# A change to a kernel

A Trainium2 kernel in Tile for eight cores. Each change is traced through the code before it is run; then its result is given, and at the end why.

## The inputs

From the reference program:

~~~python
kernel_name = 'mk_seq_preln_d1_jaxref_r4_fa48b6'
_drawn_inputs = setup_float32
def setup_float32(seed: int=0):
    np.random.seed(seed)
    _w = jnp.asarray
    def _L0_attn_setup():
        import jax, jax.numpy as jnp
        import numpy as np
        H = 16
        W = 128
        NEG = -1000000000.0
        key = jax.random.key(0)
        k1, k2 = jax.random.split(key)
        x = jax.random.normal(k1, (4, 1024, 256), dtype=jnp.float32)
        w_qkv = jax.random.normal(k2, (256, 768), dtype=jnp.float32) * 0.02
        return {'x': x, 'w_qkv': w_qkv}
    _L0_attn_in = _L0_attn_setup()
    def _L0_ffn_setup():
        import jax, jax.numpy as jnp
        import numpy as np
        ALPHA = 1.702
        LIMIT = 7.0
        K = 2
        key = jax.random.key(0)
        ks = jax.random.split(key, 4)
        B, S, H, E, I = (1, 256, 256, 8, 256)
        return {'hidden_states': jax.random.normal(ks[0], (B, S, H), jnp.float32), 'router_weight': jax.random.normal(ks[1], (E, H), jnp.float32), 'router_bias': jnp.zeros((E,), jnp.float32), 'gate_up_proj': jax.random.normal(ks[2], (E, H, 2 * I), jnp.float32) * 0.02, 'gate_up_bias': jnp.zeros((E, 2 * I), jnp.float32), 'down_proj': jax.random.normal(ks[3], (E, I, H), jnp.float32) * 0.02, 'down_bias': jnp.zeros((E, H), jnp.float32)}
    _L0_ffn_in = _L0_ffn_setup()
    _d = {'L0_attn_x': _L0_attn_in['x'], 'L0_attn_w_qkv': _L0_attn_in['w_qkv'], 'L0_ffn_router_weight': _L0_ffn_in['router_weight'], 'L0_ffn_router_bias': _L0_ffn_in['router_bias'], 'L0_ffn_gate_up_proj': _L0_ffn_in['gate_up_proj'], 'L0_ffn_gate_up_bias': _L0_ffn_in['gate_up_bias'], 'L0_ffn_down_proj': _L0_ffn_in['down_proj'], 'L0_ffn_down_bias': _L0_ffn_in['down_bias']}
    _x0 = _d['L0_attn_x']
    _d['L0_attn_x'] = jax.random.normal(jax.random.fold_in(jax.random.key(0), 1), (32, 512, 256), dtype=_x0.dtype)
    del _x0
    return _d
def setup_float32(seed=0):
    import zlib
    import numpy as np
    out = dict(_drawn_inputs(seed))
    spreads = {'L0_ffn_router_bias': (0.0, 2.0),
     'L0_ffn_gate_up_bias': (0.0, 0.439),
     'L0_ffn_down_bias': (0.0, 0.1)}
    factors = {'L0_attn_w_qkv': 2.871}
    for name, (base, spread) in spreads.items():
        noise = np.random.default_rng([zlib.crc32(name.encode()), seed]).standard_normal(out[name].shape)
        drawn = base * np.exp(spread * noise) if base else spread * noise
        out[name] = jnp.asarray(drawn.astype(out[name].dtype))
    for name, factor in factors.items():
        out[name] = (out[name] * factor).astype(out[name].dtype)
    return out
def setup_inputs():
    return {k: jnp.asarray(v).astype(jnp.bfloat16) for k, v in setup_float32(0).items()}
~~~

## The kernel

This version passes the check below.

~~~python
import math
import ml_dtypes
import numpy as np
from concourse import bass, mybir
from concourse.libnrt import PhysicalAddress
from concourse.replica_groups import get_dma_mask_from_physical, logical_to_physical_core_id
BF = mybir.dt.bfloat16
FP16 = mybir.dt.float16
F32 = mybir.dt.float32
I32 = mybir.dt.int32
U32 = mybir.dt.uint32
U16 = mybir.dt.uint16
ACT = mybir.ActivationFunctionType
OP = mybir.AluOpType
AX = mybir.AxisListType
POOL = mybir.EngineType.Pool
NSEQ = 4
L = 512
NT = L // 128
D = 256
H = 16
NE = 8
BLOCKS = [[0, 1], [2, 3]]
NB = len(BLOCKS)
TS = 128
GT = 4
MAXB = max(len(b) for b in BLOCKS)
EPS = 1e-5
ALPHA = 1.702
LIMIT = 7.0
def input_shard_spec():
    return {}
def _consts():
    p = np.arange(128)
    row2 = np.zeros((128, 128))
    row2[0] = 2
    spread = np.zeros((128, 8, 128))
    for c in range(8):
        spread[c * 16 + p % 16, c, p] = 1
    groups = {
        "b": (np.float32, {
            "ident": np.eye(128),
            "upper": p[:, None] < p[None, :],
            "ones": np.ones((128, 128)),
            "row2": row2,
            "iota": np.tile(p, (128, 1)),
            "iota8": np.tile(np.arange(8), (128, 1)),
        }),
        "h": (np.float32, {"spread": spread.reshape(128, 1024)}),
        "f": (np.float32, {
            "par": np.stack([(p // 16) % 2 == 0, (p // 16) % 2 == 1], 1),
            "iota8f": np.tile(np.arange(8), (128, 1)),
            "tstart": np.tile(np.arange(2 * MAXB * NT + NE - 1) * TS, (128, 1)),
            "tok2": 2 * (np.arange(MAXB * NT)[None, :] * 128 + p[:, None]),
        }),
    }
    res = {}
    for g, (_, c) in groups.items():
        off, o = {}, 0
        for k, v in c.items():
            off[k] = (o, v.shape[1])
            o += v.shape[1]
        res[g] = off, np.ascontiguousarray(np.concatenate([np.asarray(v, np.float32) for v in c.values()], 1))
    return res
def _phys(logical):
    return PhysicalAddress.from_phys(logical_to_physical_core_id(logical))
def kernel(tc, ins, outs):
    from contextlib import ExitStack
    nc = tc.nc
    x_in, w_in = ins["L0_attn_x"], ins["L0_attn_w_qkv"]
    rw_in, rb_in = ins["L0_ffn_router_weight"], ins["L0_ffn_router_bias"]
    gu_in, gub_in = ins["L0_ffn_gate_up_proj"], ins["L0_ffn_gate_up_bias"]
    dn_in, dnb_in = ins["L0_ffn_down_proj"], ins["L0_ffn_down_bias"]
    out = outs[0]
    es = ExitStack()
    with es:
        P = lambda name, bufs=1: es.enter_context(tc.sbuf_pool(name=name, bufs=bufs))
        cpool = P("consts")
        pers = P("pers")
        seqp = P("seq", 2)
        small = P("small", 4)
        moe = P("moe", 3)
        xgp = P("xgp", 6)
        blk = P("blk", 1)
        ps_m = es.enter_context(tc.psum_pool(name="ps_m", bufs=3))
        es_att = ExitStack()
        expp = es_att.enter_context(tc.sbuf_pool(name="exp", bufs=15))
        ps_sc = es_att.enter_context(tc.psum_pool(name="ps_sc", bufs=2))
        ps_av = es_att.enter_context(tc.psum_pool(name="ps_av", bufs=1))
        pid = nc.sync.partition_id()
        xs = [pers.tile([128, NT, D], BF, name=f"x{s}") for s in range(NSEQ)]
        def load_x(s):
            nc.sync.dma_start(
                out=xs[s][:],
                in_=x_in[bass.ds(pid * NSEQ + s, 1)].rearrange("o (t p) d -> p (o t) d", p=128),
            )
        load_x(0)
        cst = {}
        tables = _consts()
        def load_consts(g, dt, np_dt):
            off, table = tables[g]
            src = nc.inline_tensor(table.astype(np_dt))
            t = cpool.tile([128, table.shape[1]], dt, name=f"c_{g}")
            nc.scalar.dma_start(out=t[:], in_=src[:, :])
            for k, (o, n) in off.items():
                cst[k] = t[:, o : o + n]
        load_consts("b", BF, ml_dtypes.bfloat16)
        load_consts("f", F32, np.float32)
        wqkv = cpool.tile([128, 2, 768], BF, name="wqkv")
        nc.scalar.dma_start(out=wqkv[:], in_=w_in[:, :].rearrange("(k p) f -> p k f", p=128))
        ident, par, upper, ones, row2 = (cst[k] for k in ("ident", "par", "upper", "ones", "row2"))
        mhalf = cpool.tile([128, NT, 1], F32, name="mhalf")
        nc.gpsimd.memset(mhalf[:], -0.5)
        for s in range(1, NSEQ):
            load_x(s)
        vaug = [pers.tile([128, H, 17], BF, name=f"vaug{i}") for i in range(NSEQ * NT)]
        wall = cpool.tile([128, NE, 1536], BF, name="wall")
        wgu = wall[:, :, 0:1024].rearrange("p e (k f) -> p e k f", k=2)
        wdn = wall[:, :, 1024:1536].rearrange("p e (k f) -> p e k f", k=2)
        dnb = cpool.tile([128, NE, D], BF, name="dnb")
        rwT = cpool.tile([128, 2, NE], BF, name="rwT")
        def load_router():
            rw = cpool.tile([128, D], BF, name="rw")
            nc.gpsimd.memset(rw[:], 0.0)
            nc.sync.dma_start(out=rw[0:NE], in_=rw_in[:, :])
            rlast = cpool.tile([128, 1], F32, name="rlast")
            nc.vector.tensor_copy(out=rlast[:], in_=rw[:, 255:256])
            nc.vector.tensor_scalar(out=rw[:], in0=rw[:], scalar1=rlast[:], scalar2=None, op0=OP.subtract)
            nc.sync.dma_start(out=rw[0:NE, 255:256], in_=rb_in[:].rearrange("(e o) -> e o", o=1))
            pt = ps_m.tile([128, 2, 128], BF, name="pt_rw", tag="m")
            for k in range(2):
                nc.tensor.transpose(pt[:, k], rw[:, k * 128 : (k + 1) * 128], ident)
            nc.vector.tensor_copy(out=rwT[:], in_=pt[:, :, 0:NE])
        def load_experts():
            load_consts("h", FP16, np.float16)
            for k in range(2):
                rows = slice(k * 128, (k + 1) * 128)
                nc.sync.dma_start(out=wgu[:, :, k], in_=gu_in[:, rows, :].rearrange("e p f -> p e f"))
                nc.sync.dma_start(out=wdn[:, :, k], in_=dn_in[:, rows, :].rearrange("e p f -> p e f"))
            gub = cpool.tile([NE, 512], BF, name="gub")
            nc.sync.dma_start(out=gub[:], in_=gub_in[:, :])
            nc.gpsimd.tensor_scalar(out=gub[:, 256:512], in0=gub[:, 256:512], scalar1=1.0, scalar2=None, op0=OP.add)
            for e in range(NE):
                wlast = moe.tile([128, 1, 512], BF, name="wlast")
                nc.sync.dma_start(out=wlast[:], in_=gu_in[e : e + 1, 255:256, :].rearrange("e o f -> o e f").to_broadcast([128, 1, 512]))
                nc.gpsimd.tensor_tensor(
                    out=wgu[:, e], in0=wgu[:, e], in1=wlast[:].to_broadcast([128, 2, 512]), op=OP.subtract
                )
            nc.sync.dma_start(out=wgu[127:128, :, 1, :], in_=gub[:])
            nc.gpsimd.memset(dnb[:], 0.0)
            nc.sync.dma_start(out=dnb[0:1], in_=dnb_in[:, :].rearrange("(o e) f -> o e f", o=1))
        x1 = xs
        x2T = [pers.tile([128, len(q) * L, 2], BF, name=f"x2T{b}") for b, q in enumerate(BLOCKS)]
        recs = pers.tile([128, NSEQ * NT, H], F32, name="recs")
        logits = [blk.tile([128, len(q) * NT, NE], F32, name=f"logits{b}") for b, q in enumerate(BLOCKS)]
        obuf = xs
        stage = [nc.dram_tensor(f"stage{s}", [128, 7, NT, D], BF)[:, :, :, :] for s in range(2)]
        stage += [pers.tile([128, 7, NT, D], BF, name=f"stage{s}") for s in range(2, NSEQ)]
        def layernorm(src, dst):
            st = small.tile([128, NT, 6], F32, name="st")
            mv = small.tile([128, NT, 2], F32, name="mv")
            for t in range(NT):
                nc.vector.bn_stats(out=st[:, t], in_=src[:, t])
            for t in range(NT):
                nc.vector.bn_aggr(out=mv[:, t], in_=st[:, t])
            rs = small.tile([128, NT, 1], F32, name="rs")
            ve = small.tile([128, NT, 1], F32, name="ve")
            nc.vector.tensor_scalar(out=ve[:], in0=mv[:, :, 1:2], scalar1=EPS, scalar2=None, op0=OP.add)
            nc.gpsimd.tensor_tensor(out=rs[:], in0=ve[:], in1=mhalf[:], op=OP.pow)
            for t in range(NT):
                nc.vector.tensor_scalar(
                    out=dst[:, t], in0=src[:, t], scalar1=mv[:, t, 0:1], scalar2=rs[:, t],
                    op0=OP.subtract, op1=OP.mult,
                )
        pre = {}
        def pre_attn(s):
            xh = seqp.tile([128, NT, D], BF, name="xh")
            layernorm(xs[s], xh)
            pt = ps_m.tile([128, 2, L], BF, name="pt", tag="m")
            for k in range(2):
                for t in range(NT):
                    nc.tensor.transpose(pt[:, k, t * 128 : (t + 1) * 128], xh[:, t, k * 128 : (k + 1) * 128], ident)
            xT = seqp.tile([128, 2, L], BF, name="xT")
            nc.vector.tensor_copy(out=xT[:], in_=pt[:])
            kT = seqp.tile([128, 2, L], BF, name="kT")
            qe = seqp.tile([128, 2, 2, L], BF, name="qe")
            for f in range(2):
                pk = ps_m.tile([128, L], F32, name="pk", tag="m")
                for k in range(2):
                    nc.tensor.matmul(pk[:], wqkv[:, k, 256 + f * 128 : 256 + (f + 1) * 128], xT[:, k], start=k == 0, stop=k == 1)
                nc.vector.tensor_copy(out=kT[:, f], in_=pk[:])
                pq = ps_m.tile([128, L], F32, name="pq", tag="m")
                for k in range(2):
                    nc.tensor.matmul(pq[:], wqkv[:, k, f * 128 : (f + 1) * 128], xT[:, k], start=k == 0, stop=k == 1)
                for r in range(2):
                    nc.vector.tensor_scalar(out=qe[:, f, r], in0=pq[:], scalar1=par[:, r : r + 1], scalar2=None, op0=OP.mult)
            for t in range(NT):
                nc.gpsimd.memset(vaug[s * NT + t][:, :, 16:17], 1.0)
                pv = ps_m.tile([128, D], F32, name="pv", tag="m")
                for k in range(2):
                    nc.tensor.matmul(pv[:], xT[:, k, t * 128 : (t + 1) * 128], wqkv[:, k, 512:768], start=k == 0, stop=k == 1)
                nc.vector.tensor_copy(
                    out=vaug[s * NT + t][:, :, 0:16], in_=pv[:].rearrange("p (h e) -> p h e", h=H)
                )
            pre[s] = (kT, qe)
        def q_range(kb):
            return max(kb - 1, 0), min(kb + 2, NT)
        def attn(s):
            kT, qe = pre.pop(s)
            ex = {}
            pa = {}
            def av(n, f, r):
                if (f, r) == (0, 0):
                    pa[n] = ps_av.tile([128, H, 17], F32, name="pa")
                kbs = [kb for kb in range(NT) if abs(kb - n) <= 1]
                for j in range(4):
                    h = f * 8 + 2 * j + r
                    for i, kb in enumerate(kbs):
                        c = (n - q_range(kb)[0]) * 128
                        nc.tensor.matmul(
                            pa[n][:, h, :], ex[kb, f, r][:, j, c : c + 128], vaug[s * NT + kb][:, h, :],
                            start=i == 0, stop=i == len(kbs) - 1,
                        )
                if (f, r) == (1, 1):
                    g = s * NT + n
                    nc.vector.reciprocal(out=recs[:, g, :], in_=pa[n][:, :, 16])
                    at = small.tile([128, H, 16], BF, name="at")
                    nc.vector.tensor_tensor(
                        out=at[:], in0=pa[n][:, :, 0:16], in1=recs[:, g, :].unsqueeze(2).to_broadcast([128, H, 16]), op=OP.mult
                    )
                    nc.vector.tensor_tensor(
                        out=x1[s][:, n], in0=xs[s][:, n], in1=at[:].rearrange("p h e -> p (h e)"), op=OP.add
                    )
            def scores(kb, f, r):
                a, b = q_range(kb)
                n = (b - a) * 128
                et = expp.tile([128, 4, 384], BF, name="et")
                ex[kb, f, r] = et
                for jp in range(2):
                    sc = ps_sc.tile([128, 2, 512], F32, name="sc")
                    for i in range(2):
                        j = jp * 2 + i
                        nc.tensor.matmul(
                            sc[:, i, 0:n], kT[32 * j : 32 * j + 32, f, kb * 128 : (kb + 1) * 128],
                            qe[32 * j : 32 * j + 32, f, r, a * 128 : b * 128], start=True, stop=True,
                        )
                    nc.scalar.activation(
                        out=et[:, jp * 2 : jp * 2 + 2, 0:n], in_=sc[:, :, 0:n], func=ACT.Exp, scale=0.25
                    )
            todo = []
            for kb in range(NT):
                for f in range(2):
                    for r in range(2):
                        with tc.high_priority():
                            scores(kb, f, r)
                        if todo:
                            av(*todo.pop(0))
                        if kb > 0:
                            todo.append((kb - 1, f, r))
                        yield
            todo += [(NT - 1, f, r) for f in range(2) for r in range(2)]
            for one in todo:
                av(*one)
        def post(s):
            b, sb = next((b, q.index(s)) for b, q in enumerate(BLOCKS) if s in q)
            xh = seqp.tile([128, NT, D], BF, name="xh")
            layernorm(x1[s], xh)
            nc.gpsimd.memset(xh[:, :, 255:256], 1.0)
            pt = ps_m.tile([128, 2, L], BF, name="pt", tag="m")
            for k in range(2):
                for t in range(NT):
                    nc.tensor.transpose(pt[:, k, t * 128 : (t + 1) * 128], xh[:, t, k * 128 : (k + 1) * 128], ident)
            nc.vector.tensor_copy(
                out=x2T[b][:, sb * L : (sb + 1) * L, :], in_=pt[:].rearrange("p k t -> p t k")
            )
            pl = ps_m.tile([128, NT, NE], F32, name="pl", tag="m")
            for t in range(NT):
                for k in range(2):
                    o = sb * L + t * 128
                    nc.tensor.matmul(pl[:, t, :], x2T[b][:, o : o + 128, k], rwT[:, k, :], start=k == 0, stop=k == 1)
            nc.vector.tensor_copy(out=logits[b][:, sb * NT : (sb + 1) * NT, :], in_=pl[:])
        V = nc.vector
        def sizes(b):
            ntb = len(BLOCKS[b]) * NT
            ntiles = 2 * ntb * 128 // TS + NE - 1
            return ntb, ntiles, -(-ntiles // GT) * GT
        def route(b):
            NTB, NTILES, NTILES_G = sizes(b)
            lg = logits[b]
            vals = blk.tile([128, NTB, 8], F32, name=f"vals{b}")
            idx = blk.tile([128, NTB, 8], U32, name=f"idx{b}")
            for t in range(NTB):
                V.max(out=vals[:, t], in_=lg[:, t])
                V.max_index(out=idx[:, t], in_max=vals[:, t], in_values=lg[:, t])
            ev = blk.tile([128, NTB, 8], F32, name=f"ev{b}")
            V.tensor_tensor(out=ev[:], in0=vals[:], in1=vals[:, :, 0:1].to_broadcast([128, NTB, 8]), op=OP.subtract)
            nc.scalar.activation(out=ev[:], in_=ev[:], func=ACT.Exp)
            sm = blk.tile([128, NTB], F32, name=f"sm{b}")
            V.reduce_sum(out=sm[:], in_=ev[:], axis=AX.X)
            V.reciprocal(out=sm[:], in_=sm[:])
            pw = blk.tile([128, 2, NTB], F32, name=f"pw{b}")
            V.scalar_tensor_tensor(
                out=pw[:].rearrange("p k t -> p t k"), in0=ev[:, :, 0:2], scalar=0.5, in1=sm[:].unsqueeze(2).to_broadcast([128, NTB, 2]),
                op0=OP.mult, op1=OP.mult,
            )
            m12 = blk.tile([128, 2, NTB, NE], F32, name=f"m12{b}")
            for k in range(2):
                V.tensor_tensor(
                    out=m12[:, k], in0=idx[:, :, k : k + 1].to_broadcast([128, NTB, NE]),
                    in1=cst["iota8f"].unsqueeze(1).to_broadcast([128, NTB, NE]), op=OP.is_equal,
                )
            mm = blk.tile([128, NTB, NE], BF, name=f"mm{b}")
            V.tensor_tensor(out=mm[:], in0=m12[:, 0], in1=m12[:, 1], op=OP.add)
            pr = ps_m.tile([128, NTB + 1, NE], F32, name="pr", tag="m")
            nc.tensor.matmul(pr[:, 0:NTB, :], upper, mm[:], start=True, stop=False, skip_group_check=True)
            for i in range(NTB):
                nc.tensor.matmul(
                    pr[:, i + 1 :, :], ones, mm[:, i : i + 1, :].to_broadcast([128, NTB - i, NE]),
                    start=False, stop=i == NTB - 1, skip_group_check=True,
                )
            ci = blk.tile([128, NE], I32, name=f"ci{b}")
            V.tensor_scalar(out=ci[:], in0=pr[:, NTB, :], scalar1=float(TS - 1), scalar2=None, op0=OP.add)
            sh = int(math.log2(TS))
            V.tensor_scalar(out=ci[:], in0=ci[:], scalar1=sh, scalar2=sh, op0=OP.arith_shift_right, op1=OP.logical_shift_left)
            cf = blk.tile([128, NE], F32, name=f"cf{b}")
            V.tensor_copy(out=cf[:], in_=ci[:])
            end = blk.tile([128, NE], F32, name=f"end{b}")
            zero8 = blk.tile([128, NE], F32, name=f"zero8{b}")
            nc.gpsimd.memset(zero8[:], 0.0)
            V.tensor_tensor_scan(out=end[:], data0=cf[:], data1=zero8[:], initial=0.0, op0=OP.add, op1=OP.add)
            beg = blk.tile([128, NE], F32, name=f"beg{b}")
            V.tensor_tensor(out=beg[:], in0=end[:], in1=cf[:], op=OP.subtract)
            rk = blk.tile([128, NTB, NE], F32, name=f"rk{b}")
            V.tensor_tensor(out=rk[:], in0=pr[:, 0:NTB, :], in1=beg[:].unsqueeze(1).to_broadcast([128, NTB, NE]), op=OP.add)
            sl = blk.tile([128, 2, NTB, NE], F32, name=f"sl{b}")
            for k in range(2):
                V.tensor_tensor(out=sl[:, k], in0=m12[:, k], in1=rk[:], op=OP.mult)
            slot = blk.tile([128, 2 * NTB], F32, name=f"slot{b}")
            V.reduce_sum(out=slot[:], in_=sl[:].rearrange("p k t e -> p (k t) e"), axis=AX.X)
            cmp = blk.tile([1, NTILES, NE], F32, name=f"cmp{b}")
            V.tensor_tensor(
                out=cmp[:], in0=cst["tstart"][0:1, 0:NTILES].unsqueeze(2).to_broadcast([1, NTILES, NE]),
                in1=end[0:1, :].unsqueeze(1).to_broadcast([1, NTILES, NE]), op=OP.is_ge,
            )
            te = blk.tile([1, NTILES], F32, name=f"te{b}")
            V.reduce_sum(out=te[:], in_=cmp[:], axis=AX.X)
            tei = blk.tile([1, NTILES], I32, name=f"tei{b}")
            V.tensor_scalar(out=tei[:], in0=te[:], scalar1=float(NE - 1), scalar2=None, op0=OP.min)
            sloti = blk.tile([128, 2 * NTB], I32, name=f"sloti{b}")
            V.tensor_copy(out=sloti[:], in_=slot[:])
            rt = blk.tile([128, 2, 2 * NTB], I32, name=f"rt{b}")
            V.tensor_scalar(out=rt[:, 0], in0=sloti[:], scalar1=TS - 1, scalar2=None, op0=OP.bitwise_and)
            V.tensor_scalar(out=rt[:, 1], in0=sloti[:], scalar1=sh, scalar2=None, op0=OP.arith_shift_right)
            rtf = blk.tile([128, 2, 2 * NTB], BF, name=f"rtf{b}")
            V.tensor_copy(out=rtf[:], in_=rt[:])
            ohr = blk.tile([128, 2 * NTB, TS], FP16, name=f"ohr{b}")
            V.tensor_tensor(
                out=ohr[:], in0=rtf[:, 0].unsqueeze(2).to_broadcast([128, 2 * NTB, TS]),
                in1=cst["iota"].unsqueeze(1).to_broadcast([128, 2 * NTB, TS]), op=OP.is_equal,
            )
            oht = blk.tile([128, 2 * NTB, NTILES_G], FP16, name=f"oht{b}")
            V.tensor_tensor(
                out=oht[:], in0=rtf[:, 1].unsqueeze(2).to_broadcast([128, 2 * NTB, NTILES_G]),
                in1=cst["iota"][:, 0:NTILES_G].unsqueeze(1).to_broadcast([128, 2 * NTB, NTILES_G]), op=OP.is_equal,
            )
            rhs = blk.tile([128, 2 * NTB, 2, NTILES_G], FP16, name=f"rhs{b}")
            V.tensor_tensor(
                out=rhs[:, :, 0].rearrange("p (k t) n -> p k t n", k=2), in0=oht[:].rearrange("p (k t) n -> p k t n", k=2),
                in1=cst["tok2"][:, 0:NTB].unsqueeze(1).unsqueeze(3).to_broadcast([128, 2, NTB, NTILES_G]), op=OP.mult,
            )
            V.tensor_tensor(
                out=rhs[:, :, 1], in0=oht[:],
                in1=pw[:].rearrange("p k t -> p (k t)").unsqueeze(2).to_broadcast([128, 2 * NTB, NTILES_G]), op=OP.mult,
            )
            pi = ps_m.tile([128, 2, NTILES_G], F32, name="pi", tag="m")
            for q in range(2 * NTB):
                nc.tensor.matmul(pi[:], ohr[:, q], rhs[:, q], start=q == 0, stop=q == 2 * NTB - 1)
            tokh = blk.tile([128, NTILES_G], FP16, name=f"tokh{b}")
            V.tensor_copy(out=tokh[:], in_=pi[:, 0])
            pslot = blk.tile([128, NTILES_G], F32, name=f"pslot{b}")
            V.tensor_copy(out=pslot[:], in_=pi[:, 1])
            pgi = ps_m.tile([128, 8, NTILES_G], F32, name="pgi", tag="m")
            for c in range(8):
                nc.tensor.matmul(pgi[:, c], cst["spread"][:, c * 128 : (c + 1) * 128], tokh[:], start=True, stop=True)
            gi = blk.tile([128, NTILES_G * TS // 16], U16, name=f"gi{b}")
            V.tensor_copy(out=gi[:].rearrange("p (t c) -> p c t", c=8), in_=pgi[:])
            return tei, sloti, pslot, gi
        def experts(b, r):
            tei, sloti, pslot, gi = r
            NTB, NTILES, NTILES_G = sizes(b)
            yd = nc.dram_tensor(f"y_slots{b}", [NTILES * TS, D], BF)
            xg = {}
            wflat = wall[:].rearrange("p e f -> p (e f)")
            bflat = dnb[:].rearrange("p e f -> p (e f)")
            def gate_up(j):
                g, gj = divmod(j, GT)
                if gj == 0:
                    xg[g] = xgp.tile([128, GT * TS, 2], BF, name="xg")
                    nc.gpsimd.indirect_copy(
                        out=xg[g][:], data=x2T[b][:],
                        idxs=gi[:, g * GT * TS // 16 : (g + 1) * GT * TS // 16], i_know_this_is_slow=True,
                    )
                e = nc.tensor.value_load(tei[0:1, j : j + 1], min_val=0, max_val=NE - 1)
                pg = ps_pg.tile([128, 512], F32, name="pg")
                for k in range(2):
                    nc.tensor.matmul(
                        pg[:], xg[g][:, gj * TS : (gj + 1) * TS, k], wflat[:, bass.ds(e * 1536 + k * 512, 512)],
                        start=k == 0, stop=k == 1,
                    )
                gate, up = pg[:, 0:256], pg[:, 256:512]
                th = moe.tile([128, D], BF, name="th")
                nc.scalar.activation(out=th[:], in_=gate, func=ACT.Tanh, scale=ALPHA / 2)
                uc = moe.tile([128, D], BF, name="uc")
                V.tensor_scalar(out=uc[:], in0=up, scalar1=1.0 - LIMIT, scalar2=1.0 + LIMIT, op0=OP.max, op1=OP.min)
                V.scalar_tensor_tensor(out=uc[:], in0=gate, scalar=LIMIT, in1=uc[:], op0=OP.min, op1=OP.mult)
                ac = moe.tile([128, 2, 128], BF, name="ac")
                V.scalar_tensor_tensor(
                    out=ac[:].rearrange("p c t -> p (c t)"), in0=th[:], scalar=1.0, in1=uc[:], op0=OP.add, op1=OP.mult
                )
                return e, ac
            def transpose(e, ac):
                pt = ps_m.tile([128, 2, 128], BF, name="pt_ac", tag="m")
                for k in range(2):
                    nc.tensor.transpose(pt[:, k], ac[:, k], ident)
                act = moe.tile([128, 2, 128], BF, name="act")
                nc.scalar.activation(out=act[:], in_=pt[:], func=ACT.Copy)
                return e, act
            def down(j, e, act):
                py = ps_py.tile([128, D], F32, name="py")
                nc.tensor.matmul(py[:], row2, bflat[:, bass.ds(e * 256, 256)], start=True, stop=False)
                for k in range(2):
                    nc.tensor.matmul(
                        py[:], act[:, k], wflat[:, bass.ds(e * 1536 + (1024 + k * 256), 256)], start=False, stop=k == 1
                    )
                y = moe.tile([128, D], BF, name="y")
                nc.scalar.activation(out=y[:], in_=py[:], func=ACT.Copy, scale=pslot[:, j : j + 1])
                nc.sync.dma_start(out=yd[j * TS : (j + 1) * TS, :], in_=y[:])
            gu, tr = {}, {}
            for j in range(NTILES + 2):
                if j < NTILES:
                    gu[j] = gate_up(j)
                if 0 <= j - 1 < NTILES:
                    tr[j - 1] = transpose(*gu.pop(j - 1))
                if 0 <= j - 2:
                    down(j - 2, *tr.pop(j - 2))
                yield
            for k in range(2):
                for t in range(NTB):
                    s = BLOCKS[b][t // NT]
                    q = k * NTB + t
                    nc.gpsimd.indirect_dma_start(
                        out=xs[s][:, t % NT], out_offset=None, in_=yd[:, :],
                        in_offset=bass.IndirectOffsetOnAxis(ap=sloti[:].bitcast(U32)[:, q : q + 1], axis=0),
                        compute_op=OP.add,
                    )
        with tc.collective(replica_groups=[list(range(8))], shared_outs=[t[:] for t in stage], sems=NSEQ) as cc:
            def send(b):
                for arm in tc.SwitchCoreId([POOL], n=128):
                    r = arm.logical % 8
                    base = arm.logical - r
                    if r:
                        to = _phys(base)
                        for s in BLOCKS[b]:
                            cc.remote_dma(
                                stage[s][:, r - 1], obuf[s][:], remote_sem=cc.sems[s], pid=to.pnc, routing_id=to.rid,
                                dma_engine_mask=get_dma_mask_from_physical(arm.pa.phys, to.phys),
                            )
                    elif b == 0:
                        cc.wait_entry_barrier(synchronizes=[t[:] for t in stage])
            def collect(b):
                for arm in tc.SwitchCoreId([POOL], n=128):
                    r = arm.logical % 8
                    base = arm.logical - r
                    if r == 0:
                        n = sum(
                            get_dma_mask_from_physical(_phys(base + q).phys, arm.pa.phys).bit_count() for q in range(1, 8)
                        )
                        for s in BLOCKS[b]:
                            cc.wait_inc(cc.sems[s], n, acquire=[stage[s][:]])
                for s in BLOCKS[b]:
                    for q in range(8):
                        nc.sync.dma_start(
                            out=out[NSEQ * q + s].rearrange("(t p) d -> p t d", p=128),
                            in_=stage[s][:, q - 1] if q else obuf[s][:], cond=(pid == 0), cond_hint=True,
                        )
            def run(*gens):
                for g in gens:
                    for _ in g:
                        pass
            def merge(a, na, b, nb):
                ib = 0
                for ia, _ in enumerate(a):
                    while ib < nb and ib * na < ia * nb:
                        next(b)
                        ib += 1
                run(b)
            with tc.high_priority():
                pre_attn(0)
            load_router()
            pre_attn(1)
            run(attn(0))
            pre_attn(2)
            post(0)
            load_experts()
            run(attn(1))
            pre_attn(3)
            post(1)
            r0 = route(0)
            run(attn(2))
            post(2)
            run(attn(3))
            post(3)
            es_att.close()
            ps_pg = es.enter_context(tc.psum_pool(name="ps_pg", bufs=3))
            ps_py = es.enter_context(tc.psum_pool(name="ps_py", bufs=2))
            r1 = route(1)
            run(experts(0, r0))
            send(0)
            run(experts(1, r1))
            collect(0)
            send(1)
            collect(1)
~~~

## The check

Each version is built for the chip and then run in the instruction-level simulator with its race detector on. The run must end, and the outputs must be finite and agree with the reference within bounds. A version can fail by a data race, a semaphore race, a deadlock, NaN or inf, wrong values, a read of memory that it has not written, or a refusal by the build. The simulator fills memory that was never written with NaN and refuses most reads of bytes that still belong to an earlier tile. Tile gives a tile its slot at its first write; tiles of one tag take their slots in the order in which the code first writes them, while other ready work may be reordered; a deadlock over slots is found when the kernel is built. The race detector takes semaphore waits and drains, with what follows from them, as order. Queue order serves between TensorE's matmuls and transposes, except in the row-tile case below; on another engine it does not order a compute instruction's write after an earlier compute instruction's read, whatever the distance. It also counts as data races, when nothing orders them, two engines on one PSUM bank and 32-partition quadrant, reads included; two matmuls from different row tiles of one tiling mode into one bank and quadrant; and two Pool instructions in which different Q7 cores both read or both write the same 16 partitions, the cores being counted from each operand's start partition. A wait on an engine's compute instruction covers its earlier compute instructions. Most reads of SBUF or PSUM bytes last written under another tensor's name are refused, padding included.

## Change 1, to the kernel above

~~~diff
--- before.py
+++ after.py
@@ -1,4 +1,5 @@
 import math
+from itertools import islice
 import ml_dtypes
 import numpy as np
 from concourse import bass, mybir
@@ -20,7 +21,7 @@
 D = 256
 H = 16
 NE = 8
-BLOCKS = [[0, 1], [2, 3]]
+BLOCKS = [[0], [1, 2], [3]]
 NB = len(BLOCKS)
 TS = 128
 GT = 4
@@ -82,10 +83,12 @@
         moe = P("moe", 3)
         xgp = P("xgp", 6)
         blk = P("blk", 1)
-        ps_m = es.enter_context(tc.psum_pool(name="ps_m", bufs=3))
+        ps_m = es.enter_context(tc.psum_pool(name="ps_m", bufs=2))
+        ps_pg = [es.enter_context(tc.psum_pool(name="ps_pg", bufs=1))]
+        ps_py = [es.enter_context(tc.psum_pool(name="ps_py", bufs=1))]
         es_att = ExitStack()
         expp = es_att.enter_context(tc.sbuf_pool(name="exp", bufs=15))
-        ps_sc = es_att.enter_context(tc.psum_pool(name="ps_sc", bufs=2))
+        ps_sc = es_att.enter_context(tc.psum_pool(name="ps_sc", bufs=3))
         ps_av = es_att.enter_context(tc.psum_pool(name="ps_av", bufs=1))
         pid = nc.sync.partition_id()
         xs = [pers.tile([128, NT, D], BF, name=f"x{s}") for s in range(NSEQ)]
@@ -156,7 +159,21 @@
         obuf = xs
         stage = [nc.dram_tensor(f"stage{s}", [128, 7, NT, D], BF)[:, :, :, :] for s in range(2)]
         stage += [pers.tile([128, 7, NT, D], BF, name=f"stage{s}") for s in range(2, NSEQ)]
-        def layernorm(src, dst):
+        V = nc.vector
+        def rsqrt_newton(out, v):
+            shp = list(v.shape)
+            y = small.tile(shp, F32, name="ny")
+            a = small.tile(shp, F32, name="na")
+            V.tensor_scalar(out=a[:].bitcast(I32), in0=v[:].bitcast(I32), scalar1=1, scalar2=None, op0=OP.arith_shift_right)
+            V.tensor_scalar(
+                out=y[:].bitcast(I32), in0=a[:].bitcast(I32), scalar1=-1.0, scalar2=float(0x5F3759DF), op0=OP.mult, op1=OP.add
+            )
+            for i in range(2):
+                V.tensor_tensor(out=a[:], in0=y[:], in1=y[:], op=OP.mult)
+                V.tensor_tensor(out=a[:], in0=a[:], in1=v[:], op=OP.mult)
+                V.tensor_scalar(out=a[:], in0=a[:], scalar1=-0.5, scalar2=1.5, op0=OP.mult, op1=OP.add)
+                V.tensor_tensor(out=out[:] if i else y[:], in0=y[:], in1=a[:], op=OP.mult)
+        def layernorm(src, dst, urgent):
             st = small.tile([128, NT, 6], F32, name="st")
             mv = small.tile([128, NT, 2], F32, name="mv")
             for t in range(NT):
@@ -166,16 +183,19 @@
             rs = small.tile([128, NT, 1], F32, name="rs")
             ve = small.tile([128, NT, 1], F32, name="ve")
             nc.vector.tensor_scalar(out=ve[:], in0=mv[:, :, 1:2], scalar1=EPS, scalar2=None, op0=OP.add)
-            nc.gpsimd.tensor_tensor(out=rs[:], in0=ve[:], in1=mhalf[:], op=OP.pow)
+            if urgent:
+                rsqrt_newton(rs, ve)
+            else:
+                nc.gpsimd.tensor_tensor(out=rs[:], in0=ve[:], in1=mhalf[:], op=OP.pow)
             for t in range(NT):
-                nc.vector.tensor_scalar(
+                (nc.vector if urgent else nc.gpsimd).tensor_scalar(
                     out=dst[:, t], in0=src[:, t], scalar1=mv[:, t, 0:1], scalar2=rs[:, t],
                     op0=OP.subtract, op1=OP.mult,
                 )
         pre = {}
         def pre_attn(s):
             xh = seqp.tile([128, NT, D], BF, name="xh")
-            layernorm(xs[s], xh)
+            layernorm(xs[s], xh, s == 0)
             pt = ps_m.tile([128, 2, L], BF, name="pt", tag="m")
             for k in range(2):
                 for t in range(NT):
@@ -236,23 +256,23 @@
                 n = (b - a) * 128
                 et = expp.tile([128, 4, 384], BF, name="et")
                 ex[kb, f, r] = et
-                for jp in range(2):
-                    sc = ps_sc.tile([128, 2, 512], F32, name="sc")
-                    for i in range(2):
-                        j = jp * 2 + i
-                        nc.tensor.matmul(
-                            sc[:, i, 0:n], kT[32 * j : 32 * j + 32, f, kb * 128 : (kb + 1) * 128],
-                            qe[32 * j : 32 * j + 32, f, r, a * 128 : b * 128], start=True, stop=True,
-                        )
+                g = 512 // n
+                for j0 in range(0, 4, g):
+                    sc = ps_sc.tile([128, 512], F32, name="sc")
+                    with tc.high_priority():
+                        for j in range(j0, j0 + g):
+                            nc.tensor.matmul(
+                                sc[:, (j - j0) * n : (j - j0 + 1) * n], kT[32 * j : 32 * j + 32, f, kb * 128 : (kb + 1) * 128],
+                                qe[32 * j : 32 * j + 32, f, r, a * 128 : b * 128], start=True, stop=True,
+                            )
                     nc.scalar.activation(
-                        out=et[:, jp * 2 : jp * 2 + 2, 0:n], in_=sc[:, :, 0:n], func=ACT.Exp, scale=0.25
+                        out=et[:, j0 : j0 + g, 0:n], in_=sc[:, 0 : g * n].rearrange("p (g n) -> p g n", g=g), func=ACT.Exp, scale=0.25
                     )
             todo = []
             for kb in range(NT):
                 for f in range(2):
                     for r in range(2):
-                        with tc.high_priority():
-                            scores(kb, f, r)
+                        scores(kb, f, r)
                         if todo:
                             av(*todo.pop(0))
                         if kb > 0:
@@ -264,7 +284,7 @@
         def post(s):
             b, sb = next((b, q.index(s)) for b, q in enumerate(BLOCKS) if s in q)
             xh = seqp.tile([128, NT, D], BF, name="xh")
-            layernorm(x1[s], xh)
+            layernorm(x1[s], xh, True)
             nc.gpsimd.memset(xh[:, :, 255:256], 1.0)
             pt = ps_m.tile([128, 2, L], BF, name="pt", tag="m")
             for k in range(2):
@@ -279,7 +299,6 @@
                     o = sb * L + t * 128
                     nc.tensor.matmul(pl[:, t, :], x2T[b][:, o : o + 128, k], rwT[:, k, :], start=k == 0, stop=k == 1)
             nc.vector.tensor_copy(out=logits[b][:, sb * NT : (sb + 1) * NT, :], in_=pl[:])
-        V = nc.vector
         def sizes(b):
             ntb = len(BLOCKS[b]) * NT
             ntiles = 2 * ntb * 128 // TS + NE - 1
@@ -401,7 +420,7 @@
                         idxs=gi[:, g * GT * TS // 16 : (g + 1) * GT * TS // 16], i_know_this_is_slow=True,
                     )
                 e = nc.tensor.value_load(tei[0:1, j : j + 1], min_val=0, max_val=NE - 1)
-                pg = ps_pg.tile([128, 512], F32, name="pg")
+                pg = ps_pg[j % len(ps_pg)].tile([128, 512], F32, name="pg", tag="pg")
                 for k in range(2):
                     nc.tensor.matmul(
                         pg[:], xg[g][:, gj * TS : (gj + 1) * TS, k], wflat[:, bass.ds(e * 1536 + k * 512, 512)],
@@ -419,14 +438,14 @@
                 )
                 return e, ac
             def transpose(e, ac):
-                pt = ps_m.tile([128, 2, 128], BF, name="pt_ac", tag="m")
+                pt = ps_py[0].tile([128, 2, 128], BF, name="pt_ac", tag="py")
                 for k in range(2):
                     nc.tensor.transpose(pt[:, k], ac[:, k], ident)
                 act = moe.tile([128, 2, 128], BF, name="act")
                 nc.scalar.activation(out=act[:], in_=pt[:], func=ACT.Copy)
                 return e, act
             def down(j, e, act):
-                py = ps_py.tile([128, D], F32, name="py")
+                py = ps_py[-1].tile([128, D], F32, name="py", tag="py")
                 nc.tensor.matmul(py[:], row2, bflat[:, bass.ds(e * 256, 256)], start=True, stop=False)
                 for k in range(2):
                     nc.tensor.matmul(
@@ -502,21 +521,31 @@
             pre_attn(2)
             post(0)
             load_experts()
-            run(attn(1))
-            pre_attn(3)
-            post(1)
             r0 = route(0)
-            run(attn(2))
-            post(2)
-            run(attn(3))
-            post(3)
+            r = {}
+            def first():
+                yield from attn(1)
+                pre_attn(3)
+                post(1)
+                yield from attn(2)
+                post(2)
+                r[1] = route(1)
+            def second():
+                yield from attn(3)
+                post(3)
+                r[2] = route(2)
+            merge(first(), 32, experts(0, r0), sizes(0)[1] + 2)
+            e1 = experts(1, r[1])
+            merge(second(), 18, islice(e1, 8), 8)
             es_att.close()
-            ps_pg = es.enter_context(tc.psum_pool(name="ps_pg", bufs=3))
-            ps_py = es.enter_context(tc.psum_pool(name="ps_py", bufs=2))
-            r1 = route(1)
-            run(experts(0, r0))
+            two = es.enter_context(tc.psum_pool(name="ps_pg2", bufs=2))
+            ps_pg += [two, two]
+            ps_py.append(es.enter_context(tc.psum_pool(name="ps_py2", bufs=2)))
             send(0)
-            run(experts(1, r1))
+            run(e1)
+            send(1)
             collect(0)
-            send(1)
+            run(experts(2, r[2]))
             collect(1)
+            send(2)
+            collect(2)
~~~

### Trace

1. The hunks, in order.
 - Import of `islice`.
 - `BLOCKS` becomes `[[0], [1, 2], [3]]`. It sizes `x2T`, `logits`, the `blk` tiles, `yd` and `sizes(b)`.
 - PSUM pools: `ps_m` 3→2. `ps_pg` and `ps_py` become lists, opened early with one buffer each. `ps_sc` 2→3.
 - `V = nc.vector` moves up. New `rsqrt_newton` uses tags `ny` and `na` in `small`.
 - `layernorm` takes `urgent`: Newton plus VectorE, or Pool `pow` plus Pool `tensor_scalar`.
 - `scores`: `sc` goes from `[128, 2, 512]` to `[128, 512]` F32, with `g = 512 // n` heads in one tile. The priority scope moves.
 - `experts`: `pg` is picked by `j % len(ps_pg)`. `pt_ac` moves to `ps_py[0]` under tag `py`, and `py` uses `ps_py[-1]`.
 - Driver: `merge` interleaves attention with the experts, three routes run, and the sends and collects are reordered.

2. PSUM space. A bank is 2 KiB per partition.
 - `ps_m` takes 2 banks, since `pt` is 2·512·2 = 2048 bytes.
 - `pg` is 512·4 = 2048 bytes, one bank. Tag `py` takes one bank.
 - `sc` is 512·4 = 2048 bytes, so three buffers take 3 banks. `pa` is 16·17·4 = 1088 bytes, one bank.
 - The sum is 2+1+1+3+1 = 8 of 8.
 - After `es_att.close()` four banks return, and `two` (2) plus `ps_py2` (2) take them. Space closes.

3. Block sizes.
 - `sizes(0)`: NTB = 4, NTILES = 8+7 = 15, NTILES_G = 16.
 - `sizes(1)`: NTB = 8, NTILES = 23, NTILES_G = 24. `sizes(2)` equals `sizes(0)`.
 - `MAXB` stays 2, so `tstart` has 2·2·4+7 = 23 columns and `tok2` has 8, enough for every block.
 - `gi` for block 0 is 16·128/16 = 128 columns, and the last group reads `gi[:, 96:128]`. In range.
 - `ohr` totals (8+16+8)·256 = 8192 bytes, against 2·16·256 = 8192 before. SBUF growth is small elsewhere.

4. Generators.
 - `first()` yields 16 for `attn(1)` and 16 for `attn(2)`, which matches `na = 32`. `experts(0, r0)` yields 17, and `nb = 15+2 = 17`.
 - In `merge`, `next(b)` runs only while `ib < nb`, so no StopIteration escapes.
 - `islice(e1, 8)` stops after eight yields and leaves `e1` usable for `run(e1)`.
 - `r[1]` is set inside `first()` before `experts(1, r[1])` is formed, and `r[2]` inside `second()` before its use. Closed.

5. Does tag `py` with one slot deadlock? At j the code writes `pt_ac` of j-1, whose only reader is the `act` copy, then `py` of j-2, whose input `act` came from an earlier `pt_ac`. For j = 2: `pt_ac(1)`, its copy, then `py(0)`, its copy to `y`. Each tile is released without needing a later tile of the tag. `act` and `ac` have three buffers with at most two or three live. No cycle.

6. New operands in `layernorm`.
 - The Pool `tensor_scalar` reads `src`, `mv` and `rs` in SBUF, so the ban on PSUM for Pool is kept. `rs` is written by Pool on the same partitions per core, and Tile orders its read and the rest.
 - Newton: `a` is v's bits shifted right by one, and `y` is `0x5F3759DF - a` computed in fp32. Values near 1.6e9 round by about 64 units, far below the seed's own error. Two Newton steps follow, with `out` written on i = 1. Numerically sound.
 - `na` and `ny` are written before being read.

7. Scores, by hand. The lines are `g = 512 // n`, `for j0 in range(0, 4, g)`, and inside, `for j in range(j0, j0 + g)` a matmul to `sc[:, (j - j0) * n : (j - j0 + 1) * n]` from `kT[32 * j : 32 * j + 32, ...]` and `qe[32 * j : 32 * j + 32, ...]`.
 - kb = 0: `q_range` gives (0, 2), n = 256, g = 2. With j0 = 0 one `sc` bank is used. j = 0 reads partitions 0–31 and writes columns 0–255. j = 1 reads partitions 32–63 and writes columns 256–511.
 - kb = 1: (0, 3), n = 384, g = 1, one matmul per bank. kb = 2: (1, 4), the same.
 - kb = 3: (2, 4), n = 256, g = 2, the kb = 0 shape again.
 - The activation view `sc[:, 0 : g * n]` covers exactly what was written in each case.

8. Are the two matmuls of one `sc` tile allowed together? The contraction has 32 rows, so the operands' start partition picks the row tile: 0 for j = 0, 32 for j = 1. The output has 128 partitions, hence all four quadrants, in both. They are therefore two row tiles of one tiling mode, writing one bank and the same quadrants. The Trainium skill's PSUM page states that different row tiles cannot access the same PSUM bank at the same time and that software must synchronise them. Measured, such a pair raises error 1004 at four or more fp32 columns, and here there are 256. Disjoint columns do not help, since the bank is one RAM per partition.

9. Does something order them? Tile gives two TensorE instructions queue order only, and the check excepts row tiles from queue order. No instruction of another engine sits between j = 0 and j = 1. The second matmul reads `kT` and `qe` bytes produced before the first could run, and the slot's release was already waited for at the first write. `tc.high_priority()` sets order of issue only. The only reader, the `Exp` activation, comes after both. So no semaphore or drain lies between the two.

10. Was this present before? The old tile `[128, 2, 512]` F32 was 4096 bytes, and `sc[:, i, 0:n]` put each j in its own bank. Between generations in one slot the `Exp` read intervened, and the next writer waits on that release. The old layout kept row tiles apart, and the new one merges them at kb = 0 and kb = 3.

11. Does the `start=True` of j = 1 damage j = 0's data? `first_mm` clears bits over the bank, not bytes, and neither group accumulates a second matmul. So the values would be right in a sequential run, and the failure is the conflict itself.

12. Sends and collects. `send(0)` waits for the entry barrier on r = 0. Each sequence has its own `cc.sems[s]`, and `send(1)`, `send(2)` follow the expert gathers of their blocks. `collect(b)` waits once per s. Every s in 0..3 appears once over the three blocks. Nothing fails here.

13. Weighing. The build finds space and no slot cycle, indices are in range, and values are sound. The one fault is the pair of row tiles in one `sc` bank, met in the first `scores(0, 0, 0)` of `attn(0)` and on every schedule, because no wait can come between j = 0 and j = 1. The forecast is a data race of the PSUM bank kind.

Verdict before the run: it fails with a data race (chance of passing: 4 in 100).

### Result

The version failed with a data race.

~~~text
concourse.bass_interp.WorkerRaceCondition: Worker process crashed during simulation: 1 (exit code 1), 2 (exit code 1), 3 (exit code 1), 4 (exit code 1), 5 (exit code 1), 6 (exit code 1), 7 (exit code 1), 8 (exit code 1)
Worker 1 raised bass_rust.PsumBankConflict: PSUM bank conflict (core 0): PE WRITE(sc_347) and the earlier PE WRITE(sc_347) both use PSUM bank 4, partitions 0-31, and nothing orders them: the earlier instruction is PE instruction #30 and engine PE is only synchronized with PE instructions through #24. PSUM collision: two Tensor Engine matmuls from different row tiles (stationary operands at SBUF partitions 0 and 32, tiling mode 32x128) write the same PSUM bank quadrant (partitions 0-127 and 0-127) without ordering. The PE array runs different row tiles of one tiling mode concurrently; on trn2 t [cut]
Prior Instruction I-348 :  PE Matmult wait:S[DVE_88]>=46 out=[dt.float32@sc_347_set:[[512, 128], [1, 256]]] in=[dt.bfloat16@qe_226_set:[[2048, 32], [1, 256]], dt.bfloat16@kT_225_set:[[1024, 32], [1, 128]]] start_tensor_calc=True stop_tensor_calc=True tile_size=(32, 128) tile_position=(0, 0) ldweights=False  layer=timed_kernel
Current Instruction I-349 :  PE Matmult out=[dt.float32@sc_347_set+256:[[512, 128], [1, 256]]] in=[dt.bfloat16@qe_226_set+65536:[[2048, 32], [1, 256]], dt.bfloat16@kT_225_set+32768:[[1024, 32], [1, 128]]] start_tensor_calc=True stop_tensor_calc=True tile_size=(32, 128) tile_position=(32, 0) ldweights=False  update:S[PE_88]+=3 layer=timed_kernel
Prior Instruction Traceback:
File "kernel.py", line 520, in kernel
run(attn(0))
File "kernel.py", line 507, in run
for _ in g:
File "kernel.py", line 275, in attn
scores(kb, f, r)
File "kernel.py", line 264, in scores
nc.tensor.ma
~~~

## Trying a fix

Step 8 found it: instructions #30 (I-348) and I-349 are j = 0 and j = 1 of `sc_347`, stationary partitions 0 and 32, bank 4, 256 columns each. The repair must give every row tile its own bank; `g = 512 // n` sets the sharing for kb = 0 and 3.

~~~diff
--- before.py
+++ after.py
@@ -257,5 +257,5 @@
                 et = expp.tile([128, 4, 384], BF, name="et")
                 ex[kb, f, r] = et
-                g = 512 // n
+                g = 1
                 for j0 in range(0, 4, g):
                     sc = ps_sc.tile([128, 512], F32, name="sc")
~~~

With `g = 1` each `sc` tile gets one matmul, and the next one in its slot waits for the `Exp`. The view with g = 1 already served n = 384. PSUM stays at 8 banks; kb = 0 and 3 write four `sc` tiles per call instead of two, over three slots, with no cycle. The run stopped in `attn(0)`; the order of the merged experts, Pool `layernorm` and reordered sends traces clean. Chance of passing: 86 in 100.

The patched version passed the check.

The pass confirms that no unordered pair of row tiles is left in an `sc` bank, and bears out the slot count; it was not run on a chip. The patch cures the fault: no two heads share an `sc` tile, and where a later head reuses a slot's bank, its matmul waits for the `Exp` that read the earlier one. A bank for every row tile was not the only repair, since a wait between the two matmuls would also have ordered them. It gives up the packing at kb = 0 and 3, where `scores` now makes four `Exp` calls instead of two. The other hunks passed together, none tested alone.

## Why change 1 failed

The rule is in the message and on the Trainium skill's PSUM page: matmuls from different row tiles of one tiling mode may not write one bank and quadrant unordered, and disjoint columns do not help. Before the change, `sc[:, i, 0:n]` gave each head of a `[128, 2, 512]` tile its own bank, and the `Exp` read stood between two uses of a slot.

A chip would be harmed: the skill measured error 1004 for such pairs at four or more fp32 columns; here each writes 256.

The trace in hindsight. The forecast was right. Steps 7 to 9 decided it.

The failing version reached simulation, so the build's space and slot doubts of steps 2, 3 and 5 were settled there. That run did not settle steps 6 and 12; the patched version keeps the Newton and driver lines they examined, and passes. Step 12's "`collect(b)` waits once per s" is inexact: `cc.wait_inc` only announces the count and holds no engine, and it is this core's later reads and writes of `stage[s]` that wait for it.

To carry over. When a change packs several matmuls into one PSUM bank, compare the row tiles, which the operands' start partitions give, and the quadrants that the outputs cover. Two matmuls from different row tiles of one tiling mode may write one bank and quadrant only with an order other than queue order between them.
